# First node transform: residual split step and edge scatter scheduled together on the Pool queue, with a deeper residual ring

A Trainium2 kernel in raw Bass, reviewed for correctness before it was run.

## The reference

~~~python
import numpy as np
import jax
import jax.numpy as jnp
def _softmax(x, axis=-1):
    return jax.nn.softmax(x, axis=axis)
def _gelu(x):
    return jax.nn.gelu(x, approximate=True)
def _silu(x):
    return jax.nn.silu(x)
def _sigmoid(x):
    return jax.nn.sigmoid(x)
def _layernorm(x, axis=-1, eps=1e-05):
    m = jnp.mean(x, axis=axis, keepdims=True)
    v = jnp.var(x, axis=axis, keepdims=True)
    return (x - m) / jnp.sqrt(v + eps)
def _scatter_add(tgt, idx, src, axis=0):
    return tgt.at[idx].add(src)
def _segment_sum(src, seg, n):
    return jax.ops.segment_sum(src, seg, n)
kernel_name = 'mk_gnn_ffn_d1_gnn_r64_30b0cf'
def setup_inputs(seed: int=0):
    np.random.seed(seed)
    _w = jnp.asarray
    def _rec_inputs():
        import jax
        import jax.numpy as jnp
        _gk = jax.random.key(seed)
        x = -6.415e-05 + 1 * jax.random.normal(jax.random.fold_in(_gk, 1), (20000, 512), jnp.float32)
        src = jax.random.randint(jax.random.fold_in(_gk, 2), (10000,), 0, 20000, jnp.int32)
        dst = jnp.minimum((20000 * jax.random.uniform(jax.random.fold_in(_gk, 3), (10000,)) ** 2.0).astype(jnp.int32), 19999)
        _o = jnp.argsort(dst, stable=True)
        src = src[_o]
        dst = dst[_o]
        return (x, src, dst)
    x, src, dst = _rec_inputs()
    def _L0_gnn_setup():
        import jax, jax.numpy as jnp
        import numpy as np
        N = 20000
        E = 5000
        H = 4
        C = 128
        IN = 512
        NEG_SLOPE = 0.2
        def _gatv2(x, src, dst, Wl, bl, Wr, br, att, bias):
            xl = (x @ Wl + bl).reshape(N, H, C)
            xr = (x @ Wr + br).reshape(N, H, C)
            e = jax.nn.leaky_relu(xl[src] + xr[dst], NEG_SLOPE)
            logits = jnp.einsum('ehc,hc->eh', e, att)
            m = jax.ops.segment_max(logits, dst, num_segments=N)
            p = jnp.exp(logits - m[dst])
            s = jax.ops.segment_sum(p, dst, num_segments=N)
            alpha = p / s[dst]
            out = jax.ops.segment_sum(xl[src] * alpha[..., None], dst, num_segments=N)
            return out.reshape(N, H * C) + bias
        key = jax.random.key(seed)
        ks = jax.random.split(key, 16)
        inp = {}
        inp['x'] = jax.random.normal(ks[0], (N, IN), dtype=jnp.float32)
        inp['edge_index'] = jax.random.randint(ks[1], (2, E), 0, N, dtype=jnp.int64)
        in_dims = [IN, H * C]
        k = 2
        for l, d in enumerate(in_dims):
            s = 1.0 / np.sqrt(d)
            inp[f'Wl{l}'] = jax.random.normal(ks[k], (d, H * C), jnp.float32) * s
            k += 1
            inp[f'bl{l}'] = jnp.zeros((H * C,), jnp.float32)
            inp[f'Wr{l}'] = jax.random.normal(ks[k], (d, H * C), jnp.float32) * s
            k += 1
            inp[f'br{l}'] = jnp.zeros((H * C,), jnp.float32)
            inp[f'att{l}'] = jax.random.normal(ks[k], (H, C), jnp.float32) * (1.0 / np.sqrt(C))
            k += 1
            inp[f'bias{l}'] = jnp.zeros((H * C,), jnp.float32)
        return inp
    _L0_gnn_all = _L0_gnn_setup()
    _L0_gnn_in = {k: v for k, v in _L0_gnn_all.items() if k in ('Wl0', 'bl0', 'Wr0', 'br0', 'att0', 'bias0', 'Wl1', 'bl1', 'Wr1', 'br1', 'att1', 'bias1')}
    del _L0_gnn_all
    def _L0_ffn_setup():
        import jax, jax.numpy as jnp
        import numpy as np
        B, S, D, F, E = (8, 64, 512, 32, 8)
        INIT_LAMBDA = 0.2
        LN_EPS = 1e-05
        LN_MERGE = 0.03
        key = jax.random.key(seed)
        ks = jax.random.split(key, 12)
        n = lambda k, shp, s=1.0: jax.random.normal(k, shp, dtype=jnp.float32) * s
        return {'hidden_states': n(ks[0], (B, S, D)), 'gfc1_w': n(ks[1], (D, D), 0.01), 'gfc1_b': jnp.zeros((D,), jnp.float32), 'gfc2_w': n(ks[2], (E, D), 0.01), 'gfc2_b': jnp.full((E,), INIT_LAMBDA, dtype=jnp.float32), 'W1': n(ks[3], (F, D), 0.02), 'b1': jnp.zeros((F,), jnp.float32), 'W2': n(ks[4], (D, F), 0.02), 'b2': jnp.zeros((D,), jnp.float32), 'ln_g': jnp.ones((D,), jnp.float32), 'ln_b': jnp.zeros((D,), jnp.float32), 'tv_W1': n(ks[5], (E, F, D), 0.02), 'tv_b1': n(ks[6], (E, F), 0.02), 'tv_W2': n(ks[7], (E, D, F), 0.02), 'tv_b2': n(ks[8], (E, D), 0.02), 'tv_ln_g': n(ks[9], (E, D), 0.02), 'tv_ln_b': n(ks[10], (E, D), 0.02)}
    _L0_ffn_all = _L0_ffn_setup()
    _L0_ffn_in = {k: v for k, v in _L0_ffn_all.items() if k in ('gfc1_w', 'gfc1_b', 'gfc2_w', 'gfc2_b', 'W1', 'b1', 'W2', 'b2', 'ln_g', 'ln_b', 'tv_W1', 'tv_b1', 'tv_W2', 'tv_b2', 'tv_ln_g', 'tv_ln_b')}
    del _L0_ffn_all
    return {'x': x, 'src': src, 'dst': dst, 'L0_gnn_Wl0': _L0_gnn_in['Wl0'], 'L0_gnn_bl0': _L0_gnn_in['bl0'], 'L0_gnn_Wr0': _L0_gnn_in['Wr0'], 'L0_gnn_br0': _L0_gnn_in['br0'], 'L0_gnn_att0': _L0_gnn_in['att0'], 'L0_gnn_bias0': _L0_gnn_in['bias0'], 'L0_gnn_Wl1': _L0_gnn_in['Wl1'], 'L0_gnn_bl1': _L0_gnn_in['bl1'], 'L0_gnn_Wr1': _L0_gnn_in['Wr1'], 'L0_gnn_br1': _L0_gnn_in['br1'], 'L0_gnn_att1': _L0_gnn_in['att1'], 'L0_gnn_bias1': _L0_gnn_in['bias1'], 'L0_ffn_gfc1_w': _L0_ffn_in['gfc1_w'], 'L0_ffn_gfc1_b': _L0_ffn_in['gfc1_b'], 'L0_ffn_gfc2_w': _L0_ffn_in['gfc2_w'], 'L0_ffn_gfc2_b': _L0_ffn_in['gfc2_b'], 'L0_ffn_W1': _L0_ffn_in['W1'], 'L0_ffn_b1': _L0_ffn_in['b1'], 'L0_ffn_W2': _L0_ffn_in['W2'], 'L0_ffn_b2': _L0_ffn_in['b2'], 'L0_ffn_ln_g': _L0_ffn_in['ln_g'], 'L0_ffn_ln_b': _L0_ffn_in['ln_b'], 'L0_ffn_tv_W1': _L0_ffn_in['tv_W1'], 'L0_ffn_tv_b1': _L0_ffn_in['tv_b1'], 'L0_ffn_tv_W2': _L0_ffn_in['tv_W2'], 'L0_ffn_tv_b2': _L0_ffn_in['tv_b2'], 'L0_ffn_tv_ln_g': _L0_ffn_in['tv_ln_g'], 'L0_ffn_tv_ln_b': _L0_ffn_in['tv_ln_b']}
def reference(x, src, dst, L0_gnn_Wl0, L0_gnn_bl0, L0_gnn_Wr0, L0_gnn_br0, L0_gnn_att0, L0_gnn_bias0, L0_gnn_Wl1, L0_gnn_bl1, L0_gnn_Wr1, L0_gnn_br1, L0_gnn_att1, L0_gnn_bias1, L0_ffn_gfc1_w, L0_ffn_gfc1_b, L0_ffn_gfc2_w, L0_ffn_gfc2_b, L0_ffn_W1, L0_ffn_b1, L0_ffn_W2, L0_ffn_b2, L0_ffn_ln_g, L0_ffn_ln_b, L0_ffn_tv_W1, L0_ffn_tv_b1, L0_ffn_tv_W2, L0_ffn_tv_b2, L0_ffn_tv_ln_g, L0_ffn_tv_ln_b):
    import jax
    import jax.numpy as jnp
    def _L0_gnn_ref(x, edge_index, Wl0, bl0, Wr0, br0, att0, bias0, Wl1, bl1, Wr1, br1, att1, bias1):
        import jax, jax.numpy as jnp
        import numpy as np
        N = 20000
        E = 5000
        H = 4
        C = 128
        IN = 512
        NEG_SLOPE = 0.2
        def _gatv2(x, src, dst, Wl, bl, Wr, br, att, bias):
            xl = (x @ Wl + bl).reshape(N, H, C)
            xr = (x @ Wr + br).reshape(N, H, C)
            e = jax.nn.leaky_relu(xl[src] + xr[dst], NEG_SLOPE)
            logits = jnp.einsum('ehc,hc->eh', e, att)
            m = jax.ops.segment_max(logits, dst, num_segments=N)
            p = jnp.exp(logits - m[dst])
            s = jax.ops.segment_sum(p, dst, num_segments=N)
            alpha = p / s[dst]
            out = jax.ops.segment_sum(xl[src] * alpha[..., None], dst, num_segments=N)
            return out.reshape(N, H * C) + bias
        loops = jnp.arange(N, dtype=edge_index.dtype)
        src = jnp.concatenate([edge_index[0], loops])
        dst = jnp.concatenate([edge_index[1], loops])
        h = _gatv2(x, src, dst, Wl0, bl0, Wr0, br0, att0, bias0)
        h = jax.nn.elu(h)
        h = _gatv2(h, src, dst, Wl1, bl1, Wr1, br1, att1, bias1)
        return h
    def _L0_ffn_ref(hidden_states, gfc1_w, gfc1_b, gfc2_w, gfc2_b, W1, b1, W2, b2, ln_g, ln_b, tv_W1, tv_b1, tv_W2, tv_b2, tv_ln_g, tv_ln_b):
        import jax, jax.numpy as jnp
        import numpy as np
        B, S, D, F, E = (8, 64, 512, 32, 8)
        INIT_LAMBDA = 0.2
        LN_EPS = 1e-05
        LN_MERGE = 0.03
        x = hidden_states
        gh = jax.nn.relu(jnp.einsum('bsd,hd->bsh', x, gfc1_w) + gfc1_b)
        g = (jnp.einsum('bsh,eh->bse', gh, gfc2_w) + gfc2_b).mean(axis=1)
        W1m = W1 + jnp.einsum('be,efd->bfd', g, tv_W1)
        b1m = b1 + g @ tv_b1
        W2m = W2 + jnp.einsum('be,edf->bdf', g, tv_W2)
        b2m = b2 + g @ tv_b2
        lng = ln_g + LN_MERGE * (tv_ln_g - ln_g).sum(axis=0)
        lnb = ln_b + LN_MERGE * (tv_ln_b - ln_b).sum(axis=0)
        h = jax.nn.relu(jnp.einsum('bsd,bfd->bsf', x, W1m) + b1m[:, None, :])
        out = jnp.einsum('bsf,bdf->bsd', h, W2m) + b2m[:, None, :]
        res = x + out
        mu = res.mean(axis=-1, keepdims=True)
        var = res.var(axis=-1, keepdims=True)
        return (res - mu) * jax.lax.rsqrt(var + LN_EPS) * lng + lnb
    edge_index = jnp.stack([src, dst])
    x = x + _L0_gnn_ref(_layernorm(x, axis=-1), edge_index, L0_gnn_Wl0, L0_gnn_bl0, L0_gnn_Wr0, L0_gnn_br0, L0_gnn_att0, L0_gnn_bias0, L0_gnn_Wl1, L0_gnn_bl1, L0_gnn_Wr1, L0_gnn_br1, L0_gnn_att1, L0_gnn_bias1)
    x = x + _L0_ffn_ref(_layernorm(x, axis=-1)[None], L0_ffn_gfc1_w, L0_ffn_gfc1_b, L0_ffn_gfc2_w, L0_ffn_gfc2_b, L0_ffn_W1, L0_ffn_b1, L0_ffn_W2, L0_ffn_b2, L0_ffn_ln_g, L0_ffn_ln_b, L0_ffn_tv_W1, L0_ffn_tv_b1, L0_ffn_tv_W2, L0_ffn_tv_b2, L0_ffn_tv_ln_g, L0_ffn_tv_ln_b)[0]
    return x
_drawn_inputs = setup_inputs
def setup_inputs(seed=0):
    import zlib
    import numpy as np
    out = dict(_drawn_inputs(seed))
    spreads = {'L0_gnn_bl0': (0.0, 0.1),
     'L0_gnn_br0': (0.0, 2.0),
     'L0_gnn_bias0': (0.0, 0.1),
     'L0_gnn_bl1': (0.0, 0.1),
     'L0_gnn_br1': (0.0, 2.0),
     'L0_gnn_bias1': (0.0, 0.1),
     'L0_ffn_gfc1_b': (0.0, 0.8),
     'L0_ffn_gfc2_b': (0.20000000298023224, 0.6),
     'L0_ffn_b1': (0.0, 0.8),
     'L0_ffn_b2': (0.0, 2.0),
     'L0_ffn_ln_g': (1.0, 0.2),
     'L0_ffn_ln_b': (0.0, 0.1)}
    factors = {'L0_gnn_Wr1': 11.566,
     'L0_ffn_gfc1_w': 8.0,
     'L0_ffn_gfc2_w': 8.0,
     'L0_ffn_W1': 3.723,
     'L0_ffn_W2': 2.892,
     'L0_ffn_tv_W1': 5.882,
     'L0_ffn_tv_b1': 8.0,
     'L0_ffn_tv_W2': 5.395,
     'L0_ffn_tv_b2': 28.627,
     'L0_ffn_tv_ln_g': 47.507,
     'L0_ffn_tv_ln_b': 52.085,
     'L0_gnn_Wr0': 2.749}
    for name, (base, spread) in spreads.items():
        noise = np.random.default_rng([zlib.crc32(name.encode()), seed]).standard_normal(out[name].shape)
        drawn = base * np.exp(spread * noise) if base else spread * noise
        out[name] = jnp.asarray(drawn.astype(out[name].dtype))
    for name, factor in factors.items():
        out[name] = (out[name] * factor).astype(out[name].dtype)
    return out
~~~

## The kernel before

This version passed the check below.

Parts that the change does not touch are left out, as marked.

~~~python
import numpy as np
from contextlib import ExitStack
import concourse.bass as bass
from concourse import mybir
F32 = mybir.dt.float32
F32R = mybir.dt.float32r
BF16 = mybir.dt.bfloat16
I32 = mybir.dt.int32
U32 = mybir.dt.uint32
ALU = mybir.AluOpType
ACT = mybir.ActivationFunctionType
AX = mybir.AxisListType
P = 128
D = 512
H = 4
C = D // H
KC = D // P
F = 32
FS = 3 * F + 2
NE = 8
SLOPE = 0.2
EPS = 1e-5
MERGE = 0.03
BIG = 1e30
SKIP = 32768.0
G = 5
R = 13
XR = 8
TR = 4
DR = 5
SR = 4
MR = 8
AR = 4
WR = 4
ZR = 3
GT = 4
GX = 9
OR = 6
FY = 8
VR = 12
def pipeline(n, steps):
    for k in range(-max(a for _, a in steps), n):
        for step, ahead in steps:
# ... lines 44 to 64 left out
def group(nc, c, name, products, **rings):
    s = {p: c.enter_context(nc.semaphore(f"{name}_{p}")) for p in products.split()}
    for p, n in rings.items():
        s[p] = [c.enter_context(nc.semaphore(f"{name}_{p}{u}")) for u in range(n)]
    c.callback(lambda: clear(nc, [q for v in s.values() for q in (v if type(v) is list else [v])]))
    return s
def build(nc, x, xT, xT_rest, src, dst, w, out):
    N, E = x.shape[0], src.shape[0]
# ... lines 73 to 76 left out
    T = -(-(e_tiles) // G) * G
    ctx = ExitStack()
    def sb(name, shape, dt=F32):
        return ctx.enter_context(nc.sbuf_tensor(name, shape, dt))
    rows = [nc.dram_tensor(f"rows{l}", [N, 2, D], F32, kind="Internal") for l in range(2)]
    touched = [nc.dram_tensor(f"touched{l}", [P * T, D], F32, kind="Internal") for l in range(2)]
    ordered = nc.dram_tensor("ordered", [P * T + T, 2], I32, kind="Internal")
    trails = [nc.dram_tensor(f"trails{l}", [P, 2 * H], F32, kind="Internal") for l in range(2)]
    nT_table = nc.dram_tensor("nT_table", [-(-n_tiles // GT), P, KC, GT * P], F32, kind="Internal")
    with ctx:
# ... lines 87 to 95 left out
        g["gathered"] = [ctx.enter_context(nc.semaphore(f"gathered{u}")) for u in range(R)]
        g["gathered_before"] = [0] * R
        g["w_added"] = [ctx.enter_context(nc.semaphore(f"w_added{u}")) for u in range(WR)]
        for k in ("pads_stored", "dst_all_loaded", "scattered", "window_loaded", "row_fetched", "join_stored"):
            g[k] = ctx.enter_context(nc.semaphore(k))
        g["banks"] = [ctx.enter_context(nc.psum_tensor(f"bank{i}", [P, D], F32)) for i in range(8)]
        with ExitStack() as gnn:
            def sb(name, shape, dt=F32):
                return gnn.enter_context(nc.sbuf_tensor(name, shape, dt))
# ... lines 105 to 120 left out
        with ExitStack() as c:
            def sb(name, shape, dt=F32):
                return c.enter_context(nc.sbuf_tensor(name, shape, dt))
            g["ln_g"], g["ln_b"] = sb("ln_g", [P, D]), sb("ln_b", [P, D])
            g["w1m"], g["b1m"] = sb("w1m", [P, KC, 3, F]), sb("b1m", [3 * F, 1])
            g["w2parts"], g["hidden"] = sb("w2parts", [FS, D], F32R), sb("hidden", [FS, 2, GT * P], F32R)
            g["mean"] = sb("mean", [P, KC])
            with ExitStack() as c2:
                inputs = merge_inputs(nc, c2, w, g)
                gate(nc, g, inputs)
                merge(nc, g, inputs)
            ffn(nc, out, g)
def transform_first(nc, g):
    N, E, T, w = g["N"], g["E"], g["T"], g["w"]
    n_tiles, n_full, n_rest = g["n_tiles"], g["n_full"], g["n_rest"]
    e_full, e_rest, e_tiles = g["e_full"], g["e_rest"], g["e_tiles"]
    x, xT, xT_rest, table, ordered = g["x"], g["xT"], g["xT_rest"], g["rows"][0], g["ordered"]
    ident, ident16, earlier, eps = (g[k] for k in ("ident", "ident16", "earlier", "eps"))
    whi, wlo, banks, node_slot = g["whi"], g["wlo"], g["banks"], g["node_slot"]
    A = n_tiles
    psL, psH = banks[0:3], [banks[3][:, 0:A], banks[3][:, 256:256 + A]]
    psV, psJ = ([m[:, c0:c1] for m in banks[4:6]] for c0, c1 in ((0, A), (256, 256 + A)))
    psD, psO = [m[:, 0:P // 2] for m in banks[6:8]], banks[3]
    HIST, RANK = 2, 48
    hist_tiles = -(-e_tiles // HIST)
    OFFSETS = hist_tiles + 2
    DERIVE = RANK + e_tiles + 10
    half = -(-e_tiles // 2)
    assert OFFSETS < RANK and DERIVE < n_tiles
    def size(t):
        return P if t < n_full else n_rest
    def e_size(j):
        return P if j < e_full else e_rest
    def edge_tile(i):
        return i // 2 + (half if i % 2 else 0)
    with ExitStack() as c:
        def sb(name, shape, dt=F32):
            return c.enter_context(nc.sbuf_tensor(name, shape, dt))
        wl = sb("wl", [P, KC, D])
        mean_of = sb("mean_of", [P, P])
        xin, xTin = sb("xin", [P, XR, D]), sb("xTin", [P, TR, KC, P])
        hi, lo = sb("t0_hi", [P, 3, KC, P], F32R), sb("t0_lo", [P, 2, KC, P], F32R)
        row = sb("t0_row", [P, DR, 2, D])
        st6, mv = sb("t0_st6", [P, 2, 6]), sb("t0_mv", [P, MR, 2])
        add_bias = sb("add_bias", [P, D])
        src_i, dst_i = sb("src_i", [P, e_tiles], I32), sb("dst_i", [P, e_tiles], I32)
        pair = sb("pair", [P, e_tiles, 2], I32)
        pad = sb("pad", [1, P * T + 1 - E, 2], I32)
        pad0 = sb("pad0", [1, 2], I32)
        dst_f, hi_f, lo_f = sb("dst_f", [P, e_tiles]), sb("hi_f", [P, e_tiles]), sb("lo_f", [P, e_tiles])
        hi_i = sb("hi_i", [P, e_tiles], I32)
        count = sb("count", [P, 160])
        of_hi, of_lo = sb("of_hi", [P, e_tiles, A], BF16), sb("of_lo", [P, e_tiles, P], BF16)
        before = sb("before", [P, P])
        ones = sb("t0_ones", [P, P])
        dst_all = sb("dst_all", [P, e_full * P], I32)
        dst_rest = sb("dst_rest", [P, max(e_rest, 1)], I32)
        hist, upto, offset = sb("hist", [P, 2, A]), sb("upto", [P, A]), sb("offset", [P, 2, 2, A])
        lo_T = sb("lo_T", [P, 2, P])
        junk, junk2 = sb("junk", [P, A]), sb("junk2", [P, P])
        val, dup = sb("val", [P, e_tiles]), sb("dup", [P, e_tiles])
        place = sb("place", [P, e_tiles], I32)
        window = sb("window", [P, T + 2, 2], I32)
        dest = sb("dest", [P, T + 2])
        unlike, inside = sb("unlike", [P, T]), sb("inside", [P, T])
        ends_f, own = sb("ends_f", [P, 1]), sb("own", [P, 1])
        tail = sb("tail", [P, P])
        s = group(nc, c, "t0", "wl_loaded w_mean w_centred w_high w_low wr_loaded vectors_loaded att_loaded edges_loaded "
                  "zeroed masks edge_digits paired chain stats aggregated scale inverted offset normed high low "
                  "multiplied left one_hots hist hist_copied sums base base_ready slots digit_T digit_copied looked_up counted "
                  "valued running placed tail_spread tail_row",
                  loaded=XR, loaded_T=TR, stored=DR)
        block = c.enter_context(nc.Block())
        @block.sync
        def _(sp):
# ... lines 196 to 200 left out
            def load_T(t):
                r, u = size(t), t % TR
                need(sp, s["low"], t - TR + 1)
                if t < n_full:
                    sp.dma_start(xTin[:, u, :, :], xT[t, :, :, :]).then_inc(s["loaded_T"][u], 16)
                else:
                    sp.dma_start(xTin[:, u, :, 0:r], xT_rest[:, :, :]).then_inc(s["loaded_T"][u], 16)
            def store(t):
                r, u = size(t), t % DR
                sp.wait_ge(s["normed"], t + 1)
                sp.wait_ge(s["left"], t + 1)
                sp.dma_start(table[t * P:t * P + r, :, :], row[0:r, u, :, :]).then_inc(s["stored"][u], 16)
            pipeline(n_tiles, [(load, 9), (load_T, 8), (store, 0)])
            for u in range(DR):
                sp.wait_ge(s["stored"][u], 16 * len(range(u, n_tiles, DR)))
        @block.gpsimd
        def _(pool):
# ... lines 218 to 225 left out
            pool.memset(pad[:, 0:P * T - E, 0:1], N).then_inc(s["zeroed"], 1)
            pool.memset(pad[:, P * T - E:, 0:1], -2).then_inc(s["zeroed"], 1)
            pool.affine_select(out=ident[:, :], in_=ident[:, :], compare_op=ALU.is_equal, fill=0.0, base=0,
                               pattern=[[-1, P]], channel_multiplier=1).then_inc(s["masks"], 1)
            pool.affine_select(out=earlier[:, :], in_=earlier[:, :], compare_op=ALU.is_gt, fill=0.0, base=0,
                               pattern=[[-1, P]], channel_multiplier=1).then_inc(s["masks"], 1)
            pool.affine_select(out=before[:, :], in_=before[:, :], compare_op=ALU.is_gt, fill=0.0, base=0,
                               pattern=[[1, P]], channel_multiplier=-1).then_inc(s["masks"], 1)
            pool.wait_ge(s["zeroed"], 9)
            pool.dma_start(ordered[0:1, :], pad0[:, :]).then_inc(g["pads_stored"], 16)
            pool.dma_start(ordered[E + 1:P * T + 2, :].rearrange("(a n) b -> a n b", a=1), pad[:, :, :]).then_inc(g["pads_stored"], 16)
            pool.dma_start(dst_all[:, :], bcast(g["dst"][0:e_full * P])).then_inc(g["dst_all_loaded"], 16)
            if e_rest:
                pool.dma_start(dst_rest[:, :], bcast(g["dst"][e_full * P:E])).then_inc(g["dst_all_loaded"], 16)
            pool.wait_ge(s["edges_loaded"], 16 * (4 if e_rest else 2))
            pool.tensor_copy(pair[:, :, 0], dst_i[:, :]).then_inc(s["paired"], 1)
            pool.tensor_copy(pair[:, :, 1], src_i[:, :]).then_inc(s["paired"], 1)
            pool.wait_ge(s["paired"], 2)
            for i in range(e_tiles):
                j = edge_tile(i)
                r = e_size(j)
                pool.wait_ge(s["placed"], i + 1)
                pool.indirect_dma_start(ordered[:, :], bass.IndirectOffsetOnAxis(place[0:r, j:j + 1].bitcast(U32), 0),
                                        pair[0:r, j, :], None).then_inc(g["scattered"], 16)
            pool.wait_ge(g["pads_stored"], 32)
            pool.wait_ge(g["scattered"], 16 * e_tiles)
            pool.dma_start(window[:, 0:T, :], ordered[0:P * T, :].rearrange("(p t) b -> p t b", p=P)).then_inc(g["window_loaded"], 16)
            pool.dma_start(window[:, T:T + 2, :],
                           ordered[T:T + P * T, :].rearrange("(p t) b -> p t b", p=P)[:, 0:2, :]).then_inc(g["window_loaded"], 16)
            pool.wait_ge(g["window_loaded"], 32)
        @block.scalar
        def _(act):
            act.wait_ge(s["zeroed"], 7)
            act.dma_start(dst_i[:, 0:e_full], g["dst"][0:e_full * P].rearrange("(p t) -> p t", p=P)).then_inc(s["edges_loaded"], 16)
            act.dma_start(src_i[:, 0:e_full], g["src"][0:e_full * P].rearrange("(p t) -> p t", p=P)).then_inc(s["edges_loaded"], 16)
            if e_rest:
                act.dma_start(dst_i[0:e_rest, e_full:e_full + 1],
                              g["dst"][e_full * P:E].rearrange("(p t) -> p t", t=1)).then_inc(s["edges_loaded"], 16)
                act.dma_start(src_i[0:e_rest, e_full:e_full + 1],
                              g["src"][e_full * P:E].rearrange("(p t) -> p t", t=1)).then_inc(s["edges_loaded"], 16)
            act.dma_start(g["shift"][0][:, :], bcast(w["bl0"])).then_inc(s["vectors_loaded"], 16)
            act.dma_start(add_bias[:, :], bcast(w["bias0"])).then_inc(s["vectors_loaded"], 16)
            act.wait_ge(s["w_centred"], 1)
            act.copy(whi[:, :, :], wl[:, :, :]).then_inc(s["w_high"], 1)
            act.dma_start(g["wr"][:, :, :], weight_view(w["Wr0"])).then_inc(s["wr_loaded"], 16)
            for l in range(2):
                act.dma_start(g["att"][l][:, :], bcast(w[f"att{l}"])).then_inc(s["att_loaded"], 16)
# ... lines 273 to 276 left out
            def norm(t):
# ... lines 278 to 280 left out
                act.activation(row[0:r, u, 0, :], xin[0:r, t % XR, :], ACT.Identity, scale=m[:, 1:2],
                               bias=m[:, 0:1]).then_inc(s["normed"], 1)
            def high(t):
                r, b = size(t), t % 3
                act.wait_ge(s["loaded_T"][t % TR], 16 * (t // TR + 1))
                need(act, s["multiplied"], t - 2)
                act.copy(hi[:, b, :, 0:r], xTin[:, t % TR, :, 0:r]).then_inc(s["high"], 1)
            def digits_across(t):
                i = t - RANK
                if 0 <= i < e_tiles:
                    r = e_size(edge_tile(i))
                    act.wait_ge(s["digit_T"], i + 1)
# ... lines 293 to 298 left out
        def _(dve):
# ... lines 300 to 314 left out
            dve.wait_ge(s["w_mean"], 1)
            link(dve.tensor_tensor(wl[:, :, :], wl[:, :, :], psL[0][:, :].unsqueeze(1).to_broadcast([P, KC, D]), ALU.subtract))
            dve.sem_inc(s["w_centred"], 1)
            dve.wait_ge(s["w_high"], 1)
            dve.tensor_tensor(wlo[:, :, :], wl[:, :, :], whi[:, :, :].bitcast(F32), ALU.subtract).then_inc(s["w_low"], 1)
            dve.wait_ge(s["masks"], 3)
            dve.tensor_copy(ident16[:, :], ident[:, :])
            dve.wait_ge(s["vectors_loaded"], 32)
            link(dve.tensor_tensor(g["shift"][0][:, :], g["shift"][0][:, :], add_bias[:, :], ALU.add))
            dve.wait_ge(s["edges_loaded"], 16 * (4 if e_rest else 2))
            dve.tensor_copy(dst_f[:, :], dst_i[:, :])
            link(dve.tensor_scalar(hi_i[:, :], dst_i[:, :], 7, None, ALU.arith_shift_right))
            link(dve.tensor_copy(hi_f[:, :], hi_i[:, :]))
            link(dve.scalar_tensor_tensor(lo_f[:, :], hi_f[:, :], -float(P), dst_f[:, :], ALU.mult, ALU.add))
            def measure(t):
                r, u, b = size(t), t % XR, t % 2
                dve.wait_ge(s["loaded"][u], 16 * (t // XR + 1))
                need(dve, s["normed"], t - MR + 1)
                dve.bn_stats(st6[0:r, b, :], xin[0:r, u, :]).then_inc(s["stats"], 1)
                dve.wait_ge(s["stats"], t + 1)
                dve.bn_aggr(mv[0:r, t % MR, :], st6[0:r, b, :]).then_inc(s["aggregated"], 1)
            def invert(t):
                m = mv[0:size(t), t % MR, :]
                dve.wait_ge(s["scale"], t + 1)
                dve.reciprocal(m[:, 1:2], m[:, 1:2]).then_inc(s["inverted"], 1)
                dve.wait_ge(s["inverted"], t + 1)
                dve.scalar_tensor_tensor(m[:, 0:1], m[:, 0:1], -1.0, m[:, 1:2], ALU.mult, ALU.mult).then_inc(s["offset"], 1)
            def low(t):
                r, b = size(t), t % 2
                dve.wait_ge(s["high"], t + 1)
                need(dve, s["multiplied"], t - 1)
                dve.tensor_tensor(lo[:, b, :, 0:r], xTin[:, t % TR, :, 0:r], hi[:, t % 3, :, 0:r].bitcast(F32),
                                  ALU.subtract).then_inc(s["low"], 1)
            def left(t):
                r, u, m = size(t), t % DR, mv[0:size(t), t % MR, :]
                dve.wait_ge(s["multiplied"], t + 1)
                need(dve, s["stored"][u], 16 * (t // DR))
                dve.scalar_tensor_tensor(row[0:r, u, 1, :], psL[t % 3][0:r, :], m[:, 1:2], g["shift"][0][0:r, :],
                                         ALU.mult, ALU.add).then_inc(s["left"], 1)
            def one_hots(t):
                if t < hist_tiles:
                    a, b = t * HIST, min(t * HIST + HIST, e_tiles)
                    dve.tensor_tensor(of_lo[:, a:b, :], count[:, 0:P].unsqueeze(1).to_broadcast([P, b - a, P]),
                                      lo_f[:, a:b].unsqueeze(2).to_broadcast([P, b - a, P]), ALU.is_equal)
                    dve.tensor_tensor(of_hi[:, a:b, :], count[:, 0:A].unsqueeze(1).to_broadcast([P, b - a, A]),
                                      hi_f[:, a:b].unsqueeze(2).to_broadcast([P, b - a, A]), ALU.is_equal).then_inc(s["one_hots"], 1)
            def offsets(t):
                if t != OFFSETS:
                    return
                dve.wait_ge(s["hist"], 1)
                dve.tensor_copy(hist[:, 0, :], psH[0])
                dve.tensor_copy(hist[:, 1, :], psH[1]).then_inc(s["hist_copied"], 1)
                dve.wait_ge(s["sums"], 1)
                link(dve.tensor_tensor_scan(upto[:, :], ones[:, 0:1].to_broadcast([P, A]), psO[:, 256:256 + A], 0.0, ALU.mult, ALU.add))
                link(dve.tensor_tensor(upto[:, :], upto[:, :], psO[:, 256:256 + A], ALU.subtract))
                link(dve.tensor_tensor(upto[:, :], upto[:, :], psO[:, 0:A], ALU.add))
                dve.tensor_scalar(offset[:, 0, 0, :], upto[:, :], 1.0, None, ALU.add).then_inc(s["running"], 1)
# ... lines 372 to 375 left out
                dve.scalar_tensor_tensor(node_slot[:, :], upto[:, :], -1.0, hist[:, 0, :], ALU.add, ALU.add)
            def rank(t):
                i = t - RANK
                if not 0 <= i < e_tiles:
                    return
                j, side, step = edge_tile(i), i % 2, i // 2
# ... lines 382 to 393 left out
                dve.tensor_tensor(place[0:r, j:j + 1], val[0:r, j:j + 1], dup[0:r, j:j + 1], ALU.add).then_inc(s["placed"], 1)
            def derive(t):
                if t != DERIVE:
                    return
                same, gap, start_gap, first_end = (g[k] for k in ("same", "gap", "start_gap", "first_end"))
                same4, gap4, gap4_back = (g[k] for k in ("same4", "gap4", "gap4_back"))
                dve.wait_ge(g["window_loaded"], 32)
                dve.tensor_scalar(g["src_row"][:, :], window[:, 1:T + 1, 1], 2, 1, ALU.mult, ALU.add)
                link(dve.tensor_copy(dest[:, :], window[:, :, 0]))
                link(dve.tensor_scalar(g["dst_row"][:, :], dest[:, 1:T + 1], float(N - 1), None, ALU.min))
                dve.tensor_copy(tail[:, :], dest[:, T:T + 1].to_broadcast([P, P])).then_inc(s["tail_spread"], 1)
# ... lines 405 to 408 left out
                dve.tensor_tensor_scan(inside[:, :], same[:, :], same[:, :], 1.0, ALU.mult, ALU.mult)
                link(dve.tensor_copy(same4[:, :, :, :], same[:, :].rearrange("p (c g) -> p c g", g=G).unsqueeze(2)
                                     .to_broadcast([P, T // G, H, G])))
                link(dve.memset(same4[:, :, :, 0:1], 0.0))
                link(dve.tensor_scalar(gap4[:, :, :, :], same4[:, :, :, :], -1.0, BIG, ALU.add, ALU.mult))
                dve.tensor_copy(gap4_back[:, :, :, 0:G - 1], gap4[:, :, :, 1:G])
                dve.memset(gap4_back[:, :, :, G - 1:G], -BIG)
                link(dve.tensor_tensor(first_end[:, :], inside[:, :], unlike[:, :], ALU.mult))
                link(dve.tensor_reduce(g["no_join"][:, :], first_end[:, :], AX.X, ALU.add))
                link(dve.tensor_scalar(g["no_join"][:, :], g["no_join"][:, :], -1.0, 1.0, ALU.mult, ALU.add))
                link(dve.tensor_tensor(inside[:, :], first_end[:, :], count[:, 0:T], ALU.mult))
                link(dve.tensor_reduce(ends_f[:, :], inside[:, :], AX.X, ALU.add))
                link(dve.tensor_reduce(own[:, :], earlier[:, :], AX.X, ALU.add))
                link(dve.scalar_tensor_tensor(ends_f[:, :], own[:, :], float(T), ends_f[:, :], ALU.mult, ALU.add))
                link(dve.scalar_tensor_tensor(g["join_row"][:, :], g["no_join"][:, :], SKIP, ends_f[:, :], ALU.mult, ALU.add))
                dve.wait_ge(s["tail_row"], 1)
                link(dve.scalar_tensor_tensor(g["joins"][:, :], psO[:, 0:P], dest[:, 1:2], earlier[:, :], ALU.is_equal, ALU.mult))
                link(dve.tensor_scalar(g["joins"][:, :], g["joins"][:, :], -1.0, BIG, ALU.add, ALU.mult))
            pipeline(n_tiles, [(measure, 5), (low, 3), (invert, 3), (left, 1), (one_hots, 1), (offsets, 1), (rank, 3), (derive, 0)])
        @block.tensor
        def _(pe):
            pe.wait_ge(s["wl_loaded"], 16)
            pe.wait_ge(s["chain"], 3)
            for cc in range(KC):
                last = pe.matmul(psL[0][:, :], mean_of[:, :], wl[:, cc, :], start=(cc == 0), stop=(cc == KC - 1))
            last.then_inc(s["w_mean"], 1)
            pe.wait_ge(s["w_low"], 1)
            def multiply(t):
                r, ps = size(t), psL[t % 3]
                pe.wait_ge(s["low"], t + 1)
                need(pe, s["left"], t - 2)
                multiply_split(pe, ps[0:r, :], hi[:, t % 3, :, 0:r], lo[:, t % 2, :, 0:r], whi, wlo).then_inc(s["multiplied"], 1)
            def histogram(t):
                if t >= hist_tiles:
                    return
                pe.wait_ge(s["one_hots"], t + 1)
                for j in range(t * HIST, min(t * HIST + HIST, e_tiles)):
                    r = e_size(j)
                    last = pe.matmul(psH[j >= half], of_lo[0:r, j, :], of_hi[0:r, j, :], start=(j in (0, half)),
                                     stop=(j in (half - 1, e_tiles - 1)))
                if t == hist_tiles - 1:
                    last.then_inc(s["hist"], 1)
            def offset_sums(t):
                if t == OFFSETS:
                    pe.wait_ge(s["hist_copied"], 1)
                    for n in range(2):
                        pe.matmul(psO[:, 0:A], before[:, :], hist[:, n, :], start=(n == 0), stop=(n == 1))
                    for n in range(2):
                        last = pe.matmul(psO[:, 256:256 + A], ones[:, :], hist[:, n, :], start=(n == 0), stop=(n == 1))
                    last.then_inc(s["sums"], 1)
            def digits_across(t):
                i = t - RANK
                if 0 <= i < e_tiles:
                    j = edge_tile(i)
                    r = e_size(j)
                    need(pe, s["digit_copied"], i - 1)
                    pe.transpose(psD[i % 2].bitcast(BF16)[:, 0:r], of_lo[0:r, j, :], ident16[0:r, 0:r]).then_inc(s["digit_T"], 1)
            def look_up(t):
                i = t - RANK
                if 0 <= i < e_tiles:
                    j, side, step = edge_tile(i), i % 2, i // 2
                    r = e_size(j)
# ... lines 471 to 474 left out
            def tails_across(t):
                if t == DERIVE:
                    pe.wait_ge(s["tail_spread"], 1)
                    pe.transpose(psO[:, 0:P], tail[:, :], ident[:, :]).then_inc(s["tail_row"], 1)
            pipeline(n_tiles, [(digits_across, 6), (look_up, 4), (multiply, 2), (histogram, 0), (offset_sums, 0), (tails_across, 0)])
def edge_pass(nc, layer, g):
    T, w = g["T"], g["w"]
# ... lines 482 to 490 left out
    N, NC = g["N"], T // G
    following = "Wl1" if layer == 0 else "gfc1T"
    with ExitStack() as c:
        def sb(name, shape, dt=F32):
            return c.enter_context(nc.sbuf_tensor(f"{name}_e{layer}", shape, dt))
# ... lines 496 to 581 left out
        def _(act):
# ... lines 583 to 618 left out
            act.wait_ge(s["w_loaded"], 16)
            act.copy(whi[:, :, :], raw[:, :, :]).then_inc(s["w_high"], 1)
            act.wait_ge(s["share_in"], 1)
            act.activation(share[:, :, :], share[:, :, :], ACT.Exp).then_inc(s["share_exps"], 1)
# ... lines 623 to 626 left out
        def _(dve):
# ... lines 628 to 640 left out
            dve.tensor_tensor(root_bias[32:33, :], brow[32:33, 0, :], root_bias[32:33, :].bitcast(F32),
                              ALU.subtract).then_inc(s["ready"], 1)
            def pair_sums(t):
                u, b = t % R, t % ZR
# ... lines 645 to 663 left out
            def peaks(t):
# ... lines 665 to 683 left out
                if i:
                    dve.scalar_tensor_tensor(factor, top[:, i - 1, :, G - 1], gap[:, at:at + 1], top[:, i, :, 0],
                                             ALU.add, ALU.subtract).then_inc(s["bottom"], 1)
                else:
                    dve.memset(factor, -BIG).then_inc(s["bottom"], 1)
# ... lines 689 to 727 left out
            dve.wait_ge(s["w_high"], 1)
            dve.tensor_tensor(wlo[:, :, :], raw[:, :, :], whi[:, :, :].bitcast(F32), ALU.subtract).then_inc(s["w_low"], 1)
            dve.wait_ge(s["summed"], T)
            dve.memset(first_row, 0.0).then_inc(s["cleared"], 1)
# ... lines 732 to 744 left out
            dve.tensor_tensor(share[:, :, :], share[:, :, :], best[:, :].unsqueeze(2).to_broadcast([P, H, P]),
                              ALU.subtract).then_inc(s["share_in"], 1)
            dve.wait_ge(s["share_exps"], 2)
            link(dve.tensor_tensor(weigh_s[:, :, :], share[:, :, :], others[:, :, 1, :].rearrange("p q h -> p h q"), ALU.mult))
# ... lines 749 to 799 left out
def transform_second(nc, g):
# ... lines 801 to 807 left out
    with ExitStack() as c:
        def sb(name, shape, dt=F32):
            return c.enter_context(nc.sbuf_tensor(name, shape, dt))
# ... lines 811 to 822 left out
        def _(sp):
# ... lines 824 to 827 left out
            def store(t):
                r, u = size(t), t % VR
                sp.wait_ge(s["left"], t + 1)
                sp.dma_start(table[t * P:t * P + r, :, :], row[0:r, u, :, :]).then_inc(s["stored"][u], 16)
            pipeline(n_tiles, [(load, 11), (store, 0)])
# ... lines 833 to 842 left out
        def _(act):
# ... lines 844 to 846 left out
            def exps(t):
                r, b = size(t), t % 4
                act.wait_ge(s["negative"], t + 1)
                act.activation(mn[0:r, b, :], mn[0:r, b, :], ACT.Exp).then_inc(s["exps"], 1)
            def high(t):
                r, b = size(t), t % 3
                act.wait_ge(s["transposed"], t + 1)
                need(act, s["multiplied"], t - 2)
                act.copy(hi[:, b, :, 0:r], chunks(psT[b][:, :])[:, :, 0:r]).then_inc(s["high"], 1)
            pipeline(n_tiles, [(high, 4), (exps, 7)])
            act.wait_ge(s["wr_loaded"], 16)
        @block.vector
        def _(dve):
# ... lines 860 to 868 left out
            def features(t):
# ... lines 870 to 872 left out
                dve.scalar_tensor_tensor(row[0:r, u, 0, :], mn[0:r, b, :], -1.0, vin[0:r, u, :], ALU.add,
                                         ALU.max).then_inc(s["features"], 1)
            def low(t):
                r, b = size(t), t % 2
                dve.wait_ge(s["high"], t + 1)
                need(dve, s["multiplied"], t - 1)
                dve.tensor_tensor(lo[:, b, :, 0:r], chunks(psT[t % 3][:, :])[:, :, 0:r], hi[:, t % 3, :, 0:r].bitcast(F32),
                                  ALU.subtract).then_inc(s["low"], 1)
            def left(t):
                r, u = size(t), t % VR
                dve.wait_ge(s["multiplied"], t + 1)
                dve.tensor_tensor(row[0:r, u, 1, :], psL[t % 3][0:r, :], shift[0:r, :], ALU.add).then_inc(s["left"], 1)
            pipeline(n_tiles, [(low, 3), (features, 6), (left, 1), (negative, 8)])
        @block.tensor
        def _(pe):
# ... lines 888 to 894 left out
            def multiply(t):
                r, ps = size(t), psL[t % 3]
                pe.wait_ge(s["low"], t + 1)
                need(pe, s["left"], t - 2)
                multiply_split(pe, ps[0:r, :], hi[:, t % 3, :, 0:r], lo[:, t % 2, :, 0:r], whi, wlo).then_inc(s["multiplied"], 1)
            pipeline(n_tiles, [(transposes, 5), (multiply, 2)])
def multiply_split(pe, ps, hi, lo, whi, wlo):
    for cc in range(KC):
        pe.matmul(ps, hi[:, cc, :], whi[:, cc, :], start=(cc == 0), stop=False)
# ... lines 904 to 906 left out
def gate(nc, g, inputs):
# ... lines 908 to 917 left out
    with ExitStack() as c:
        def sb(name, shape, dt=F32):
            return c.enter_context(nc.sbuf_tensor(name, shape, dt))
# ... lines 921 to 939 left out
        def _(sp):
# ... lines 941 to 949 left out
            def store_T(t):
                q, last = divmod(t, GT)
                if last == GT - 1 or t == n_tiles - 1:
                    n = width(q)
                    sp.wait_ge(s["high"], t + 1)
                    sp.dma_start(nT_table[q, :, :, 0:n], nT[:, q % 2, :, 0:n]).then_inc(s["stored_T"][q % 2], 16)
            pipeline(n_tiles, [(load, 14), (store, 5), (store_T, 3)])
# ... lines 957 to 969 left out
        def _(act):
# ... lines 971 to 979 left out
            def norm(t):
# ... lines 981 to 984 left out
                act.activation(nrm[0:r, b, :], x1[0:r, t % XR, :], ACT.Identity, scale=m[:, 1:2],
                               bias=m[:, 0:1]).then_inc(s["normed"], 1)
            def high(t):
                r, b, q = size(t), t % 3, t // GT
                act.wait_ge(s["transposed"], t + 1)
# ... lines 990 to 992 left out
                need(act, s["stored_T"][q % 2], 16 * (q // 2))
                act.copy(nT[:, q % 2, :, at:at + r], chunks(psT[b][:, :])[:, :, 0:r]).then_inc(s["high"], 1)
            def relu(t):
                q, cc = divmod(t, GT)
                m, n = q * KC + cc, width(q)
                act.wait_ge(s["multiplied"], m + 1)
                need(act, s["units"], m - 1)
                act.activation(units[:, m % 2, 0:n], psG[cc][:, 0:n], ACT.Relu, bias=unit_bias[:, cc:cc + 1],
# ... lines 1001 to 1007 left out
        def _(dve):
            def residual(t):
# ... lines 1010 to 1012 left out
                dve.tensor_tensor(x1[0:r, t % XR, :], xin[0:r, u, :], vin[0:r, u, :], ALU.add).then_inc(s["x1"], 1)
            def measure(t):
                r, b, m = size(t), t % 2, mv[0:size(t), t % MR, :]
                dve.wait_ge(s["x1"], t + 1)
# ... lines 1017 to 1019 left out
                dve.bn_aggr(m, st6[0:r, b, :]).then_inc(s["aggregated"], 1)
            def invert(t):
                r, m = size(t), mv[0:size(t), t % MR, :]
                dve.wait_ge(s["scale"], t + 1)
# ... lines 1024 to 1026 left out
            def shift(t):
                r, u = size(t), t % OR
                need(dve, s["stored"][u], 16 * (t // OR))
                dve.tensor_tensor(shifted[0:r, u, :], x1[0:r, t % XR, :], g["ln_b"][0:r, :], ALU.add).then_inc(s["shifted"], 1)
            def low(t):
                r, b, q = size(t), t % 3, t // GT
                dve.wait_ge(s["high"], t + 1)
                at = (t % GT) * P
                dve.tensor_tensor(lo[:, q % 3, :, at:at + r], chunks(psT[b][:, :])[:, :, 0:r],
                                  hi[:, q % 3, :, at:at + r].bitcast(F32), ALU.subtract).then_inc(s["low"], 1)
            dve.memset(norm_weights[:, :], MERGE).then_inc(s["weights_set"], 1)
            dve.wait_ge(s["weights_set"], 1)
# ... lines 1039 to 1049 left out
        def _(pe):
# ... lines 1051 to 1057 left out
            def multiply(t):
                q, cc = divmod(t, GT)
                m, n, b, cols = q * KC + cc, width(q), q % 3, slice(cc * P, (cc + 1) * P)
                pe.wait_ge(s["low"], min(q * GT + GT, n_tiles))
                need(pe, s["units"], m - KC + 1)
                for k in range(KC):
                    pe.matmul(psG[cc][:, 0:n], whi[:, k, cols], hi[:, b, k, 0:n], start=(k == 0), stop=False)
                    pe.matmul(psG[cc][:, 0:n], wlo[:, k, cols], hi[:, b, k, 0:n], start=False, stop=False)
                    last = pe.matmul(psG[cc][:, 0:n], whi[:, k, cols], lo[:, b, k, 0:n], start=False, stop=(k == KC - 1))
                last.then_inc(s["multiplied"], 1)
            pe.wait_ge(s["weights_set"], 2)
            pe.wait_ge(s["norms_loaded"], 64)
# ... lines 1070 to 1075 left out
def merge_inputs(nc, c, w, g):
    w1m, b1m = g["w1m"], g["b1m"]
    def sb(name, shape):
        return c.enter_context(nc.sbuf_tensor(name, shape, F32))
# ... lines 1080 to 1086 left out
    loaded = c.enter_context(nc.semaphore("merge_loaded"))
# ... lines 1088 to 1105 left out
def merge(nc, g, inputs):
# ... lines 1107 to 1110 left out
    with ExitStack() as c:
        def sb(name, shape):
            return c.enter_context(nc.sbuf_tensor(name, shape, F32))
        high = c.enter_context(nc.sbuf_tensor("w2_high", [FS, D], F32R))
# ... lines 1115 to 1117 left out
        spread_s = c.enter_context(nc.semaphore("mean_spread"))
        gated = c.enter_context(nc.semaphore("gate_product"))
        chain = c.enter_context(nc.semaphore("merge_chain"))
# ... lines 1121 to 1158 left out
def ffn(nc, out, g):
# ... lines 1160 to 1172 left out
    with ExitStack() as c:
        def sb(name, shape):
            return c.enter_context(nc.sbuf_tensor("f_" + name, shape, F32))
# ... lines 1176 to 1202 left out
        def _(dve):
            def low_units(t):
                def step(q):
                    n, b, low = width(q), q % 2, slice(F, 2 * F)
                    dve.wait_ge(s["units"], q + 1)
                    dve.tensor_scalar(full[low, b, 0:n], psH[b][low, 0:n], b1m[low, 0:1], 0.0, ALU.add, ALU.max).then_inc(s["full"], 1)
                    dve.wait_ge(s["full"], q + 1)
                    dve.tensor_tensor(hidden[low, b, 0:n], full[low, b, 0:n], hidden[low, b, 0:n].bitcast(F32),
                                      ALU.subtract).then_inc(s["hidden"], 1)
                group_at(t, step)
            def measure(t):
                r, b = size(t), t % 2
                dve.wait_ge(s["second"], t + 1)
# ... lines 1216 to 1218 left out
                dve.bn_aggr(mv[0:r, t % MR, :], st6[0:r, b, :]).then_inc(s["aggregated"], 1)
            def invert(t):
                m = mv[0:size(t), t % MR, :]
                dve.wait_ge(s["scale"], t + 1)
# ... lines 1223 to 1271 left out
def kernel(**a):
# ... lines 1273 to 1297 left out
    for name, v in flat.items():
        v = np.ascontiguousarray(v)
        arrays[f"in_{name}"] = v
        w[name] = nc.dram_tensor(f"in_{name}", v.shape, mybir.dt.from_np(v.dtype), kind="ExternalInput").ap()
    shape = np.asarray(a["x"]).shape
    out = nc.dram_tensor("out", shape, F32, kind="ExternalOutput").ap()
# ... lines 1304 to 1307 left out
~~~

## The change

The first transform splits each transposed node tile into a rounded high part and a residual low part so that the float32r products keep float32 accuracy. This version takes the residual subtraction off the Vector engine, which already carries statistics, histograms and edge ranking, and runs it on Pool. Pool's queue becomes a software pipeline in which the subtraction, the indirect scatter of ranked edges and the read-back of the ordered window take turns. The residual ring grows from two to three slots so that Pool can run further ahead of the matmuls.

~~~diff
--- before.py
+++ after.py
@@ -140,9 +140,9 @@
     A = n_tiles
     psL, psH = banks[0:3], [banks[3][:, 0:A], banks[3][:, 256:256 + A]]
     psV, psJ = ([m[:, c0:c1] for m in banks[4:6]] for c0, c1 in ((0, A), (256, 256 + A)))
     psD, psO = [m[:, 0:P // 2] for m in banks[6:8]], banks[3]
-    HIST, RANK = 2, 48
+    HIST, RANK, LR = 2, 48, 3
     hist_tiles = -(-e_tiles // HIST)
     OFFSETS = hist_tiles + 2
     DERIVE = RANK + e_tiles + 10
     half = -(-e_tiles // 2)
@@ -158,9 +158,9 @@
             return c.enter_context(nc.sbuf_tensor(name, shape, dt))
         wl = sb("wl", [P, KC, D])
         mean_of = sb("mean_of", [P, P])
         xin, xTin = sb("xin", [P, XR, D]), sb("xTin", [P, TR, KC, P])
-        hi, lo = sb("t0_hi", [P, 3, KC, P], F32R), sb("t0_lo", [P, 2, KC, P], F32R)
+        hi, lo = sb("t0_hi", [P, 3, KC, P], F32R), sb("t0_lo", [P, LR, KC, P], F32R)
         row = sb("t0_row", [P, DR, 2, D])
         st6, mv = sb("t0_st6", [P, 2, 6]), sb("t0_mv", [P, MR, 2])
         add_bias = sb("add_bias", [P, D])
         src_i, dst_i = sb("src_i", [P, e_tiles], I32), sb("dst_i", [P, e_tiles], I32)
@@ -240,19 +240,32 @@
             pool.wait_ge(s["edges_loaded"], 16 * (4 if e_rest else 2))
             pool.tensor_copy(pair[:, :, 0], dst_i[:, :]).then_inc(s["paired"], 1)
             pool.tensor_copy(pair[:, :, 1], src_i[:, :]).then_inc(s["paired"], 1)
             pool.wait_ge(s["paired"], 2)
-            for i in range(e_tiles):
+            def low(t):
+                r, b = size(t), t % LR
+                pool.wait_ge(s["high"], t + 1)
+                need(pool, s["multiplied"], t - LR + 1)
+                pool.tensor_tensor(lo[:, b, :, 0:r], xTin[:, t % TR, :, 0:r], hi[:, t % 3, :, 0:r].bitcast(F32),
+                                   ALU.subtract).then_inc(s["low"], 1)
+            def scatter(t):
+                i = t - RANK
+                if not 0 <= i < e_tiles:
+                    return
                 j = edge_tile(i)
                 r = e_size(j)
                 pool.wait_ge(s["placed"], i + 1)
                 pool.indirect_dma_start(ordered[:, :], bass.IndirectOffsetOnAxis(place[0:r, j:j + 1].bitcast(U32), 0),
                                         pair[0:r, j, :], None).then_inc(g["scattered"], 16)
-            pool.wait_ge(g["pads_stored"], 32)
-            pool.wait_ge(g["scattered"], 16 * e_tiles)
-            pool.dma_start(window[:, 0:T, :], ordered[0:P * T, :].rearrange("(p t) b -> p t b", p=P)).then_inc(g["window_loaded"], 16)
-            pool.dma_start(window[:, T:T + 2, :],
-                           ordered[T:T + P * T, :].rearrange("(p t) b -> p t b", p=P)[:, 0:2, :]).then_inc(g["window_loaded"], 16)
+            def read_back(t):
+                if t != DERIVE:
+                    return
+                pool.wait_ge(g["pads_stored"], 32)
+                pool.wait_ge(g["scattered"], 16 * e_tiles)
+                pool.dma_start(window[:, 0:T, :], ordered[0:P * T, :].rearrange("(p t) b -> p t b", p=P)).then_inc(g["window_loaded"], 16)
+                pool.dma_start(window[:, T:T + 2, :],
+                               ordered[T:T + P * T, :].rearrange("(p t) b -> p t b", p=P)[:, 0:2, :]).then_inc(g["window_loaded"], 16)
+            pipeline(n_tiles, [(low, 3), (scatter, 2), (read_back, 5)])
             pool.wait_ge(g["window_loaded"], 32)
         @block.scalar
         def _(act):
             act.wait_ge(s["zeroed"], 7)
@@ -338,14 +351,8 @@
                 dve.wait_ge(s["scale"], t + 1)
                 dve.reciprocal(m[:, 1:2], m[:, 1:2]).then_inc(s["inverted"], 1)
                 dve.wait_ge(s["inverted"], t + 1)
                 dve.scalar_tensor_tensor(m[:, 0:1], m[:, 0:1], -1.0, m[:, 1:2], ALU.mult, ALU.mult).then_inc(s["offset"], 1)
-            def low(t):
-                r, b = size(t), t % 2
-                dve.wait_ge(s["high"], t + 1)
-                need(dve, s["multiplied"], t - 1)
-                dve.tensor_tensor(lo[:, b, :, 0:r], xTin[:, t % TR, :, 0:r], hi[:, t % 3, :, 0:r].bitcast(F32),
-                                  ALU.subtract).then_inc(s["low"], 1)
             def left(t):
                 r, u, m = size(t), t % DR, mv[0:size(t), t % MR, :]
                 dve.wait_ge(s["multiplied"], t + 1)
                 need(dve, s["stored"][u], 16 * (t // DR))
@@ -423,9 +430,9 @@
                 link(dve.scalar_tensor_tensor(g["join_row"][:, :], g["no_join"][:, :], SKIP, ends_f[:, :], ALU.mult, ALU.add))
                 dve.wait_ge(s["tail_row"], 1)
                 link(dve.scalar_tensor_tensor(g["joins"][:, :], psO[:, 0:P], dest[:, 1:2], earlier[:, :], ALU.is_equal, ALU.mult))
                 link(dve.tensor_scalar(g["joins"][:, :], g["joins"][:, :], -1.0, BIG, ALU.add, ALU.mult))
-            pipeline(n_tiles, [(measure, 5), (low, 3), (invert, 3), (left, 1), (one_hots, 1), (offsets, 1), (rank, 3), (derive, 0)])
+            pipeline(n_tiles, [(measure, 5), (invert, 3), (left, 1), (one_hots, 1), (offsets, 1), (rank, 3), (derive, 0)])
         @block.tensor
         def _(pe):
             pe.wait_ge(s["wl_loaded"], 16)
             pe.wait_ge(s["chain"], 3)
@@ -436,9 +443,9 @@
             def multiply(t):
                 r, ps = size(t), psL[t % 3]
                 pe.wait_ge(s["low"], t + 1)
                 need(pe, s["left"], t - 2)
-                multiply_split(pe, ps[0:r, :], hi[:, t % 3, :, 0:r], lo[:, t % 2, :, 0:r], whi, wlo).then_inc(s["multiplied"], 1)
+                multiply_split(pe, ps[0:r, :], hi[:, t % 3, :, 0:r], lo[:, t % LR, :, 0:r], whi, wlo).then_inc(s["multiplied"], 1)
             def histogram(t):
                 if t >= hist_tiles:
                     return
                 pe.wait_ge(s["one_hots"], t + 1)
~~~

## The check

The check is the build for the chip, then a run in the instruction-level simulator with its race detector on. The run must end, and the outputs must be finite and agree with the reference within bounds. The ways it can end:

A. it passes
B. a data race: two accesses to the same memory (SBUF, PSUM or DRAM) that nothing orders, a PSUM bank conflict among them
C. a semaphore race: a wait that different increments can meet, or an increment or clear that is not ordered with a wait and can change what the wait sees
D. deadlock or hang: instructions wait on each other for ever, whether the build finds the cycle, the simulator stops, or the run times out
E. NaN or inf turns up in an output or on the way
F. wrong values: finite, but they differ from the reference by more than the check allows
G. a read of memory that was never written or still holds another tile's data, or an access out of bounds
H. the build refuses the kernel: no space, an operand or instruction that the hardware rules do not allow, or a check of the builder such as low-precision accumulation
I. the chip stops the program with an error

## The review, before the run

Sizes: N=20000 gives `n_tiles`=157 with a last tile of 32 rows. E=10000 gives `e_tiles`=79, `T`=80, `OFFSETS`=42 and `DERIVE`=137.

**lo ring.** Pool writes `lo[:, t % LR]` after `need(pool, s["multiplied"], t - LR + 1)`. With LR=3 this means multiply(t-3), the last reader of the slot, has finished. PE reads `lo[:, t % LR, ...]` after `low >= t+1`. Both sides use the new modulus. Safe.

**hi ring.** Pool reads `hi[:, t % 3]` after `high >= t+1`. ScalarE rewrites the slot for t+3 once multiply(t) is done. Multiply(t) itself waited for Pool's low(t), so the Pool read is ordered too.

**xTin.** `load_T` waits `need(sp, s["low"], t - TR + 1)`, so low(t-4) is complete. The ScalarE read came before that low. Pool sees the load through `high`, which waited `loaded_T`.

**Count of `low`.** There is one increment per tile, 157 in all, from one in-order engine. The Vector definition and its pipeline entry are both gone, so nothing counts twice.

**Orderings Vector carried implicitly.** PE used to learn Vector's progress from `low`.
- `ident16` is written without an increment. PE still waits `one_hots` in histogram(0..39), before its first digit transpose at k=42.
- `before` and `ones` reach PE through `hist_copied`.
- `wlo` has `w_low`.
- Vector's dropped wait, `multiplied >= t-1` in low(t), equals the one in left(t-2) of the same trip.
- Vector's lost knowledge of `high` guards nothing in the visible code. It no longer touches `hi`, `lo` or `xTin`, and `mv` and `row` have their own waits.

**Deadlock.** This is the main structural hazard, since scatter now sits between critical subtractions.
- Pool's order is low(t+1), scatter(t), low(t+2). Scatter(t) waits for rank(t), which Vector runs in trip t-3 after left(t-2).
- That needs multiply(t-2), and look_up(t) comes just before it on PE. Neither needs more than low(t-2), already issued.
- The old order put low(t+2) behind rank(t+1) on Vector. The new one puts it behind rank(t), which is looser.
- The last scatter is t=126, trip 124. `read_back` runs in trip 132 after low(135).
- Vector's `derive` runs in trip 137, and PE needs multiply(139) before `tails_across`. Pool issues low(139) in trip 136 without waiting for `window_loaded`, so there is no cycle.
- At start-up, Pool issues masks, pads and `dst_all` and finishes the pair copies before it waits for `high`. ScalarE and Vector need only those earlier Pool results.

**Scatter and window.** The `placed >= i+1` wait is unchanged. The waits for 32 on `pads_stored` and 16*79 on `scattered` still precede both window loads. Each Pool subtraction reads data from other engines, so the subtractions add no Pool-to-Pool read-after-write through SBUF.

**PSUM.** The moved instruction has only SBUF operands, as Pool requires. Bank use is unchanged.

**Numerics.** The formula, float32 inputs and F32R output are the same. The Trainium skill's GPSIMD Engine Reference says ordinary elementwise work there computes in fp32, so the residual should agree. The short tile writes `0:r` and the matmul reads `0:r`.

**Space.** This place deserves the least trust. The extra slot costs 4*128*4 = 2048 bytes per partition.
- The tensors of this stage came to about 166970 bytes, led by `dst_all` 39936, `of_hi` 24806, `row` 20480, `of_lo` 20224 and `xin` 16384.
- The persistent ones add about 41000 by estimate (`whi`, `wlo`, `wr`, `shift`, `att`, the edge masks), since their allocation is not shown.
- That is about 208000 before and 210000 after. The Trainium skill's SBUF page gives roughly 208 KiB usable, 212992 bytes.
- It fits by about 3 KB, less alignment padding. An overflow needs a specific 2 KB window of hidden allocations.

The other builder risk is a Pool instruction with an F32R output, which the shown code has not used before.

Chances: A 78%, B 4%, C 2%, D 3%, E 1%, F 2%, G 1%, H 8%, I 1%.
Forecast: A

## The result

The version passed the check. It also gave the right result on a Trainium2 chip.

## Which parts matter

Each of these was run through the same check:

- the change without its part at lines 250 to 254 (from `pool.wait_ge(g["pads_stored"], 32)`) of the kernel before: deadlocked ("DeadlockException: Deadlock detected! / simulate(): machine quiescent with 55 timeline(s) still parked — deadlock: /   core 0 I-1171: parked on SemWait { wait: SyncWait { sync_type: semaphore, id: 119, ant_name: Some("scattered"), wait_mode: sem_ge_imm, wait_value: Some(1264), wait_reg: None }, receive_overhead_ns: 8 }")
- the change without its part at lines 342 to 347 (from `def low(t):`) of the kernel before: passed the check

## Why

The riskiest place is Pool's queue, where blocking scatter waits now stand between subtractions that PE needs. `pipeline(n_tiles, [(low, 3), (scatter, 2), (read_back, 5)])` gives, in code order, low(t+1), scatter(t), low(t+2).

The waiter is scatter(t), in Pool trip t-2, at `pool.wait_ge(s["placed"], i + 1)`. The increment comes from Vector's rank(t), in Vector trip t-3 after left(t-2). That left needs PE's multiply(t-2), which needs low(t-2). Pool issued low(t-2) in trip t-5, so the chain ends in work already behind the waiter. By the lines printed, a scatter lead of 6 would put low(t-2) after scatter(t) on Pool and close a cycle. That was not run.

The read-back follows the same rule. With `DERIVE` = 137 it runs in trip 132, and the last scatter (t = 126) is in trip 124. Its waits therefore need only DMAs that Pool has already issued. Vector waits for `window_loaded` in trip 137.

The first run with a part left out keeps the old straight-line waits and drops `read_back` together with the `pipeline` call. `low` and `scatter` are then defined and never called. Pool reaches the wait for `scattered` at 16 * 79 = 1264, the value in the message, and no increment comes before or after it on any queue in the code shown. The message prints one of 55 parked timelines. By the code, PE's first multiply would also starve on `low`. This run shows that the call is essential. It does not test the leads.

The second run keeps Vector's old `def low(t):`, and it passed. The definition is inert because the Vector pipeline list no longer names it. Had the entry also stayed, two engines would have counted on `low` and PE could have read an unfinished slot (not run).

The `lo` ring is ordered in both directions. Pool writes `lo[:, b, ...]` with `b = t % LR` after `need(pool, s["multiplied"], t - LR + 1)`, so multiply(t-3) is done. PE reads `lo[:, t % LR, :, 0:r]` after `low` reaches t+1. There is also a second guard: Pool waits for high(t), and ScalarE issued that after `need(act, s["multiplied"], t - 2)`, which is also multiply(t-3). Leaving `t % 2` on one side would have paired tiles wrongly (not run).

`hi` and `xTin` keep their guards. ScalarE rewrites a `hi` slot only after the multiply that waited for Pool's low, and `need(sp, s["low"], t - TR + 1)` holds the reload until low(t-4).

PE used to learn of Vector's progress through `low`. For `ident16`, which has no increment of its own, the `one_hots` waits of histogram(0..39) come before the first digit transpose in PE trip 42.

The passing build settles two further doubts. The extra 2048 bytes per partition fit, and Pool may write the F32R tile. The matching outputs settle the numerics within the check's bounds.

The evidence does not show how much space is left, whether two slots would have sufficed, or whether the move saves time.

## On a chip

The version gave the right result on a Trainium2 chip, so no ordering fault showed there and Pool's F32R subtraction was accurate enough in the run reported. The Trainium skill's GPSIMD Engine Reference says that Pool's cores are not synchronised between consecutive instructions; whether the simulator models this is not shown. By the code the residual step does not lean on that, since it reads tiles written by a DMA and by ScalarE and hands its output to PE through `low`.

## The review in hindsight

The forecast was right. The deciding step was the deadlock paragraph: it placed low(t+1), scatter(t) and low(t+2) in Pool's order, traced scatter(t) back through rank(t), left(t-2) and multiply(t-2), and ended at "Neither needs more than low(t-2), already issued." The check that `read_back` in trip 132 follows the last scatter, and that Pool issues low(139) without waiting for `window_loaded`, ruled out the other cycle it considered.

The review gave its least trust to space and put the largest share of the remaining chance, 8% of 22%, on the builder. The sum rested partly on allocations that are left out, and it said so; the build accepted the slot. Its other builder doubt, an F32R output from Pool, is answered by the same pass.

One order went unmentioned. Waiting on `high` already implies that multiply(t-3) is done, so the three-deep `lo` ring is covered by the three-deep `hi` ring as well. This strengthens the verdict and does not change it.

## What to carry to other kernels

When a step moves to another in-order queue that also holds blocking waits, write out the new queue order from the pipeline leads and follow each wait back until it ends in work already issued. Check that the step is called on exactly one engine: here a leftover definition was harmless, while a missing `pipeline` call left Pool parked on `scattered` for ever. When a ring changes depth, check the write index, the read index and the reuse wait together. Then look for unmarked results that a consumer used to learn of through the moved step's semaphore.
